# A change to a kernel

A Trainium2 kernel in Tile for eight cores. Each change is traced through the code before it is run; then its result is given, and at the end why.

## The inputs

From the reference program:

~~~python
kernel_name = 'mk_adaln_d1_jaxref_r8_443441'
~~~

The reference program's inputs, by name, type and shape, before any split over the cores:

~~~text
L0_attn_hidden_states: bfloat16 [8, 512, 128]
L0_attn_Wq: bfloat16 [128, 1024]
L0_attn_Wk: bfloat16 [128, 1024]
L0_attn_Wv: bfloat16 [128, 1024]
L0_attn_Wo: bfloat16 [1024, 128]
L0_attn_rel_bias: bfloat16 [32, 16]
L0_ffn_Wg: bfloat16 [8, 128]
L0_ffn_W1: bfloat16 [8, 352, 128]
L0_ffn_W2: bfloat16 [8, 352, 128]
L0_ffn_W3: bfloat16 [8, 128, 352]
L0_c: bfloat16 [8, 128]
L0_wmod: bfloat16 [128, 768]
~~~

## The kernel

This version passes the check below. Lines that stand in the diff are not repeated here, as marked.

~~~python
import numpy as np
from concourse import mybir
import concourse.bass as bass
F = mybir.dt.float32
FR = mybir.dt.float32r
BF = mybir.dt.bfloat16
U32 = mybir.dt.uint32
A = mybir.AluOpType
AF = mybir.ActivationFunctionType
AX = mybir.AxisListType
S, D, H, DK, E, HID = 512, 128, 16, 64, 8, 352
NB, MAXD = 32, 128
SHIFT = 20.0
NEARW = 308
GL = 435
def input_shard_spec():
    ax = ("core_a", "core_b", "hbm")
    return {"L0_attn_hidden_states": (ax, None, None), "L0_c": (ax, None)}
def _bucket(rp):
    rp = np.asarray(rp)
    nb = NB // 2
    ret = (rp > 0).astype(np.int32) * nb
    a = np.abs(rp)
    me = nb // 2
    f = np.maximum(a, 1).astype(np.float32)
    large = me + (np.log(f / np.float32(me)) / np.float32(np.log(MAXD / me)) * np.float32(nb - me)).astype(np.int32)
    large = np.minimum(large, nb - 1)
    return ret + np.where(a < me, a, large)
def _consts():
    n = np.arange(GL)
    oh = np.zeros((NB, GL), np.float32)
    oh[_bucket(217 - n), n] += 1.0
    oh[15] -= 1.0
    dl = np.zeros((NB, 128), np.float32)
    dl[31] += 1.0
    dl[15] -= 1.0
    rel = np.concatenate([oh, dl], 1)
    sel = np.zeros((E, E, 128), np.float32)
    for e in range(E):
        sel[e, e] = 1.0
    return rel, sel.reshape(E, E * 128), np.eye(128, dtype=np.float32)
def low_cols(j):
    return max(0, 128 * j - 90)
def near_end(j):
    return min(S, 128 * j + 218)
def kernel(tc, ins, outs):
    nc = tc.nc
    rel_np, sel_np, eye_np = _consts()
    rel_d = nc.inline_tensor(rel_np, name="c_rel")
    sel_d = nc.inline_tensor(sel_np, name="c_sel")
    eye_d = nc.inline_tensor(eye_np, name="c_eye")
    gscr = nc.dram_tensor("g_scratch", [H, GL], F)
    x_in, c_in = ins["L0_attn_hidden_states"], ins["L0_c"]
    PE, ACT, DVE, POOL = (
        mybir.EngineType.PE,
        mybir.EngineType.Activation,
        mybir.EngineType.DVE,
        mybir.EngineType.Pool,
# ... lines 59 to 70 stand in the diff
        nc.sync.dma_start(eye[:], eye_d[:, :])
        wmod_b = sb.tile([128, 768], BF, name="wmod_b")
        nc.scalar.dma_start(wmod_b[:], ins["L0_wmod"][:, :])
        wq = sb.tile([128, 1024], BF, name="wq")
        nc.sync.dma_start(wq[:], ins["L0_attn_Wq"][:, :])
        wkk = sb.tile([128, 1024], BF, name="wkk")
        nc.sync.dma_start(wkk[:], ins["L0_attn_Wk"][:, :])
        wv = sb.tile([128, 1024], BF, name="wv")
        nc.sync.dma_start(wv[:], ins["L0_attn_Wv"][:, :])
        relc = sb.tile([NB, GL + 128], F, name="relc")
        nc.gpsimd.dma_start(relc[:], rel_d[:, :])
        rb_b = sb.tile([NB, H], BF, name="rb_b")
        nc.gpsimd.dma_start(rb_b[:], ins["L0_attn_rel_bias"][:, :])
        shiftc = sb.tile([128, 1], F, name="shiftc")
# ... lines 85 to 94 stand in the diff
        ot = sb.tile([128, 8, S], FR, name="ot")
        x2 = sb.tile([128, 4, 128], F, name="x2")
        def layernorm(src, tag):
            st = wk.tile([128, 4, 6], F, name="st")
            mv = wk.tile([128, 4, 2], F, name="mv")
            for c in range(4):
                nc.vector.bn_stats(st[:, c, :], src[:, c, :])
                nc.vector.bn_aggr(mv[:, c, :], st[:, c, :])
            rs = wk.tile([128, 4], F, name="rs")
            nc.scalar.activation(rs[:], mv[:, :, 1], AF.Ln, bias=epsc[:, 0:1])
            rstd = wk.tile([128, 4], F, name="rstd")
            nc.scalar.activation(rstd[:], rs[:], AF.Exp, scale=-0.5)
            xh = wk.tile([128, 4, 128], F, name="xh")
            for c in range(4):
                nc.vector.tensor_scalar(xh[:, c, :], src[:, c, :], mv[:, c, 0:1], rstd[:, c : c + 1], op0=A.subtract, op1=A.mult)
            return xh
        xh = layernorm(x_b, "1")
        cf = wk.tile([128, 1], F, name="cf")
        nc.vector.tensor_copy(cf[:], c_b[:])
        e1 = wk.tile([128, 1], F, name="e1")
        ab = wk.tile([128, 1], F, name="ab")
        nc.vector.scalar_tensor_tensor(ab[:], cf[:], -1.0, cf[:], op0=A.mult, op1=A.max)
        nc.scalar.activation(e1[:], ab[:], AF.Exp, scale=-1.0)
        num = wk.tile([128, 1], F, name="num")
        ge = wk.tile([128, 1], F, name="ge")
        nc.vector.tensor_scalar(ge[:], cf[:], 0.0, None, op0=A.is_ge)
        om = wk.tile([128, 1], F, name="om")
        nc.vector.tensor_scalar(om[:], e1[:], -1.0, 1.0, op0=A.mult, op1=A.add)
        nc.vector.scalar_tensor_tensor(num[:], om[:], ge[:, 0:1], e1[:], op0=A.mult, op1=A.add)
        den = wk.tile([128, 1], F, name="den")
        nc.vector.tensor_scalar(den[:], e1[:], 1.0, None, op0=A.add)
        rden = wk.tile([128, 1], F, name="rden")
        nc.vector.reciprocal(rden[:], den[:])
        sc_ = wk.tile([128, 1], F, name="sc_")
# ... lines 129 to 150 stand in the diff
        )
        hh = sb.tile([128, S], BF, name="hh")
        hl = sb.tile([128, S], BF, name="hl")
        hhr = sb.tile([128, S], BF, name="hhr")
        hlr = sb.tile([128, S], BF, name="hlr")
# ... lines 156 to 165 stand in the diff
        nc.sync.dma_start(gscr[:, :], gsb[:])
# ... lines 167 to 174 stand in the diff
        gn_ = wk.tile([128, 2, 128], F, name="gn_")
        nc.vector.tensor_scalar(gn_[:], gpv, -1.0, 0.25, op0=A.mult, op1=A.max)
        ga_ = wk.tile([128, 2, 128], F, name="ga_")
        nc.vector.tensor_tensor(ga_[:], gn_[:], gpv, op=A.max)
        nc.vector.scalar_tensor_tensor(gB[:], sg2[:], -1.0, ga_[:], op0=A.add, op1=A.mult)
        def load_eb(i):
            t = ebp.tile([128, 2, NEARW], F, name="eb")
# ... lines 182 to 443 stand in the diff
~~~

## The check

Each version is built for the chip and then run in the instruction-level simulator with its race detector on. The run must end, and the outputs must be finite and agree with the reference within bounds. A version can fail by a data race, a semaphore race, a deadlock, NaN or inf, wrong values, a read of memory that it has not written, or a refusal by the build. The simulator fills memory that was never written with NaN and refuses most reads of bytes that still belong to an earlier tile. Tile gives a tile its slot at its first write; tiles of one tag take their slots in the order in which the code first writes them, while other ready work may be reordered; a deadlock over slots is found when the kernel is built. The race detector takes semaphore waits and drains, with what follows from them, as order. Queue order serves between TensorE's matmuls and transposes, except in the row-tile case below; on another engine it does not order a compute instruction's write after an earlier compute instruction's read, whatever the distance. It also counts as data races, when nothing orders them, two engines on one PSUM bank and 32-partition quadrant, reads included; two matmuls from different row tiles of one tiling mode into one bank and quadrant; and two Pool instructions in which different Q7 cores both read or both write the same 16 partitions, the cores being counted from each operand's start partition. A wait on an engine's compute instruction covers its earlier compute instructions. Most reads of SBUF or PSUM bytes last written under another tensor's name are refused, padding included.

## Change 1, to the kernel above

~~~diff
--- before.py
+++ after.py
@@ -59,12 +59,12 @@
     )
     with tc.sbuf_pool(name="sb", bufs=1) as sb, tc.sbuf_pool(name="wk", bufs=1) as wk, tc.sbuf_pool(
         name="nz", bufs=2
-    ) as nz, tc.sbuf_pool(name="fw", bufs=3) as fw, tc.psum_pool(
+    ) as nz, tc.sbuf_pool(name="fw", bufs=5) as fw, tc.psum_pool(
         name="ps", bufs=1
-    ) as ps, tc.sbuf_pool(name="ebp", bufs=3) as ebp, tc.sbuf_pool(name="pp", bufs=6) as pp:
+    ) as ps, tc.sbuf_pool(name="ebp", bufs=4) as ebp, tc.sbuf_pool(name="pp", bufs=5) as pp:
         nc.scalar.preload_act_table_set("natural_log_exp_and_others")
         x_b = sb.tile([128, 4, 128], BF, name="x_b")
-        nc.sync.dma_start(x_b[:], x_in[0].rearrange("(p c) d -> p c d", c=4))
+        nc.sync.dma_start(x_b[:].rearrange("p (h c) d -> p h c d", h=2), x_in[0].rearrange("(h p c) d -> p h c d", h=2, c=2))
         c_b = sb.tile([128, 1], BF, name="c_b")
         nc.scalar.dma_start(c_b[:], c_in[0:1, :].rearrange("o d -> d o"))
         eye = sb.tile([128, 128], F, name="eye")
@@ -85,10 +85,12 @@
         nc.vector.memset(shiftc[:], -SHIFT)
         epsc = sb.tile([128, 1], F, name="epsc")
         nc.vector.memset(epsc[:], 1e-5)
+        nhalf = sb.tile([128, 2], F, name="nhalf")
+        nc.vector.memset(nhalf[:], -0.5)
         vt = sb.tile([128, 4, 8, 3, 64], FR, name="vt")
         nc.gpsimd.memset(vt[:, :, :, 1, :].bitcast(F), 1.0)
-        iot = sb.tile([128, 4, E], F, name="iot")
-        nc.gpsimd.iota(iot[:], pattern=[[0, 4], [1, E]], base=0, channel_multiplier=0, allow_small_or_imprecise_dtypes=True)
+        iot = sb.tile([128, 2, E], F, name="iot")
+        nc.gpsimd.iota(iot[:], pattern=[[0, 2], [1, E]], base=0, channel_multiplier=0, allow_small_or_imprecise_dtypes=True)
         modv = sb.tile([128, 4], F, name="modv")
         gB = sb.tile([128, 2, 128], F, name="gB")
         clow = sb.tile([128, H], F, name="clow")
@@ -129,22 +131,29 @@
         nc.vector.tensor_mul(sc_[:], num[:], rden[:])
         sc = wk.tile([128, 1], F, name="sc")
         nc.vector.tensor_mul(sc[:], sc_[:], cf[:])
-        scB = wk.tile([128, 128], F, name="scB")
-        nc.vector.tensor_copy(scB[:], sc[:, 0:1].to_broadcast([128, 128]))
-        wmod = sb.tile([128, 768], F, name="wmod")
-        nc.gpsimd.tensor_copy(wmod[:], wmod_b[:])
+        scp = wk.tile([128, 3], BF, name="scp")
+        nc.vector.tensor_copy(scp[:, 0:1], sc[:])
+        scr1 = wk.tile([128, 1], F, name="scr1")
+        nc.vector.tensor_tensor(scr1[:], sc[:], scp[:, 0:1], op=A.subtract)
+        nc.vector.tensor_copy(scp[:, 1:2], scr1[:])
+        scr2 = wk.tile([128, 1], F, name="scr2")
+        nc.vector.tensor_tensor(scr2[:], scr1[:], scp[:, 1:2], op=A.subtract)
+        nc.vector.tensor_copy(scp[:, 2:3], scr2[:])
         mp = ps.tile([128, 512], F, name="mp", tag="m")
         for n, i in enumerate((0, 1, 3, 4)):
-            nc.tensor.matmul(mp[:, n : n + 1], wmod[:, i * 128 : (i + 1) * 128], sc[:], start=True, stop=True)
+            for k in range(3):
+                nc.tensor.matmul(
+                    mp[:, n : n + 1], wmod_b[:, i * 128 : (i + 1) * 128], scp[:, k : k + 1], start=(k == 0), stop=(k == 2)
+                )
         nc.vector.tensor_copy(modv[:], mp[:, 0:4])
         nc.vector.tensor_scalar(modv[:, 1:4:2], modv[:, 1:4:2], 1.0, None, op0=A.add)
-        hT = ps.tile([128, S], F, name="hT", tag="ao")
+        hT = ps.tile([128, S], F, name="hT", tag="g", bufs=3)
         for c in range(4):
             nc.tensor.transpose(hT[:, c * 128 : (c + 1) * 128], xh[:, c, :], eye[:])
         h32 = wk.tile([128, S], F, name="h32")
         nc.scalar.activation(
-            h32[:].rearrange("d (p c) -> d c p", c=4),
-            hT[:].rearrange("d (c p) -> d c p", c=4),
+            h32[:].rearrange("d (h p c) -> d h c p", h=2, c=2),
+            hT[:].rearrange("d (h c p) -> d h c p", h=2, c=2),
             AF.Identity,
             bias=modv[:, 0:1],
             scale=modv[:, 1:2],
@@ -156,10 +165,10 @@
         nc.vector.tensor_copy(hh[:], h32[:])
         nc.vector.tensor_tensor(hl[:], h32[:], hh[:], op=A.subtract)
         nc.scalar.copy(hhr[:], hh[:, ::-1])
-        nc.gpsimd.tensor_copy(hlr[:], hl[:, ::-1])
+        nc.vector.tensor_copy(hlr[:], hl[:, ::-1])
         rb = wk.tile([NB, H], F, name="rb")
         nc.gpsimd.tensor_copy(rb[:], rb_b[:])
-        gps = ps.tile([H, GL], F, name="gps", tag="ao")
+        gps = ps.tile([H, GL], F, name="gps", tag="g", bufs=3)
         nc.tensor.matmul(gps[:], rb[:], relc[:, 0:GL], start=True, stop=True)
         gsb = wk.tile([H, GL], F, name="gsb")
         nc.scalar.activation(gsb[:], gps[:], AF.Exp)
@@ -167,8 +176,18 @@
         mp2 = ps.tile([128, 512], F, name="mp2", tag="m")
         nc.tensor.matmul(mp2[:, 256:272], relc[:, GL : GL + 128], rb[:], start=True, stop=True)
         nc.vector.tensor_scalar(clow[:], mp2[:, 256:272], -SHIFT, None, op0=A.add)
+        scB = wk.tile([128, 3, 128], BF, name="scB")
+        for k in range(3):
+            nc.vector.tensor_copy(scB[:, k, :], scp[:, k : k + 1].to_broadcast([128, 128]))
         for n, i in enumerate((2, 5)):
-            nc.tensor.matmul(mp2[:, n * 128 : n * 128 + 128], scB[:], wmod[:, i * 128 : (i + 1) * 128], start=True, stop=True)
+            for k in range(3):
+                nc.tensor.matmul(
+                    mp2[:, n * 128 : n * 128 + 128],
+                    scB[:, k, :],
+                    wmod_b[:, i * 128 : (i + 1) * 128],
+                    start=(k == 0),
+                    stop=(k == 2),
+                )
         gpv = mp2[:, 0:256].rearrange("p (n d) -> p n d", n=2)
         sg2 = wk.tile([128, 2, 128], F, name="sg2")
         nc.vector.tensor_scalar(sg2[:], gpv, 0.0, 2.0, op0=A.is_ge, op1=A.mult)
@@ -182,262 +201,357 @@
             g0 = gscr[2 * i : 2 * i + 2, :]
             nc.sync.dma_start(t[:], bass.AP(tensor=g0.tensor, offset=g0.offset, ap=[[1, 128], [GL, 2], [1, NEARW]]))
             return t
-        ebs = {0: load_eb(0), 1: load_eb(1)}
+        ebs = {(0, 0): load_eb(0), (0, 1): load_eb(1)}
         wo_b = sb.tile([128, 8, 128], BF, name="wo_b")
         nc.sync.dma_start(wo_b[:], ins["L0_attn_Wo"].rearrange("(c p) d -> p c d", p=128))
         selr_f = sb.tile([E, E, 128], F, name="selr_f")
         nc.sync.dma_start(selr_f[:], sel_d.rearrange("a (b c) -> a b c", b=E))
         wg_b = sb.tile([E, 128], BF, name="wg_b")
         nc.sync.dma_start(wg_b[:], ins["L0_ffn_Wg"][:, :])
-        w3b = sb.tile([128, E, HID], BF, name="w3b")
-        nc.sync.dma_start(w3b[:], ins["L0_ffn_W3"].rearrange("e d h -> d e h"))
+        w3t = sb.tile([128, 3, E, 128], BF, name="w3t")
         w1t = sb.tile([128, E * HID], BF, name="w1t")
         w2t = sb.tile([128, E * HID], BF, name="w2t")
         nc.sync.dma_start_transpose(w1t[:], ins["L0_ffn_W1"].rearrange("e h d -> (e h) d"))
         nc.sync.dma_start_transpose(w2t[:], ins["L0_ffn_W2"].rearrange("e h d -> (e h) d"))
+        for u, h0 in enumerate((0, 128, 256)):
+            hs = min(128, HID - h0)
+            nc.sync.dma_start_transpose(
+                w3t[0:hs, u, :, :].rearrange("h e d -> h (e d)"),
+                ins["L0_ffn_W3"].rearrange("e d h -> (e d) h")[:, h0 : h0 + hs],
+            )
         wo_r = sb.tile([128, 8, 128], FR, name="wo_r")
         nc.gpsimd.tensor_copy(wo_r[:], wo_b[:])
         selr = sb.tile([E, E, 128], BF, name="selr")
-        eyeb = sb.tile([128, 128], BF, name="eyeb")
-        nc.gpsimd.tensor_copy(eyeb[:], eye[:])
+        wgf = wk.tile([E, 128], F, name="wgf")
+        nc.gpsimd.tensor_copy(wgf[:], wg_b[:])
         nc.gpsimd.tensor_copy(selr[:], selr_f[:])
         qk_hi = sb.tile([128, 8, 2, S], BF, name="qk_hi")
         qk_lo = sb.tile([128, 8, 2, S], BF, name="qk_lo")
-        tags = ["sp", "sp", "pv"]
-        nproj = [0]
-        def ptile():
-            t = tags[nproj[0] % 3]
-            nproj[0] += 1
-            return ps.tile([128, 2, S], F, name="prj", tag=t, bufs=2 if t == "sp" else 1)
-        with tc.manual_schedule(engines={PE}):
-            def proj_qk(i):
-                pj = ptile()
-                for m, (w, hs_) in enumerate(((wq, (hh, hl)), (wkk, (hhr, hlr)))):
-                    for n in range(2):
-                        nc.tensor.matmul(pj[:, m, :], w[:, i * 128 : (i + 1) * 128], hs_[n][:], start=(n == 0), stop=(n == 1))
-                nc.scalar.copy(qk_hi[:, i, :, :], pj[:])
-                nc.vector.tensor_tensor(qk_lo[:, i, :, :], pj[:], qk_hi[:, i, :, :], op=A.subtract)
-            def proj_v(j):
-                pj = ptile()
-                rev = slice((3 - j) * 128, (4 - j) * 128)
-                for half in range(2):
-                    for n, src in enumerate((hhr, hlr)):
+        NQ = S // 2
+        def gtile(shape, name, dt=F):
+            return ps.tile(shape, dt, name=name, tag="g", bufs=3)
+        def proj_qk(i):
+            for m, (w, hs_) in enumerate(((wq, (hh, hl)), (wkk, (hhr, hlr)))):
+                pj = gtile([128, S], "prj")
+                for n in range(2):
+                    nc.tensor.matmul(pj[:], w[:, i * 128 : (i + 1) * 128], hs_[n][:], start=(n == 0), stop=(n == 1))
+                nc.scalar.copy(qk_hi[:, i, m, :], pj[:])
+                nc.vector.tensor_tensor(qk_lo[:, i, m, :], pj[:], qk_hi[:, i, m, :], op=A.subtract)
+        def proj_v(j, half):
+            pj = gtile([128, S], "prv")
+            rev = slice((3 - j) * 128, (4 - j) * 128)
+            for n, src in enumerate((hhr, hlr)):
+                nc.tensor.matmul(pj[:], src[:, rev], wv[:, half * 512 : (half + 1) * 512], start=(n == 0), stop=(n == 1))
+            srcv = pj[:].rearrange("p (h u d) -> p h u d", u=2, d=64)
+            dst = vt[:, j, half * 4 : half * 4 + 4, 0:3:2, :]
+            if j % 2:
+                nc.vector.tensor_copy(dst, srcv)
+            else:
+                nc.scalar.copy(dst, srcv)
+        Ps, pvt, ozt = {}, {}, {}
+        JU = {0: ((0, 1), (2, 3)), 1: ((1, 2), (3, 0))}
+        def scores(s, u):
+            h, i = s
+            q0 = h * NQ
+            sp = ps.tile([128, 2, 2, NQ], F, name="sp", tag="sp", bufs=2)
+            P = pp.tile([128, 2, 2, NQ], FR, name="P")
+            for g, j in enumerate(JU[h][u]):
+                for n, (kk, qq) in enumerate(((qk_hi, qk_hi), (qk_lo, qk_hi), (qk_hi, qk_lo))):
+                    for a in range(2):
+                        r = slice(a * 64, a * 64 + 64)
                         nc.tensor.matmul(
-                            pj[:, half, :], src[:, rev], wv[:, half * 512 : (half + 1) * 512], start=(n == 0), stop=(n == 1)
+                            sp[:, a, g, :],
+                            kk[r, i, 1, (3 - j) * 128 : (4 - j) * 128],
+                            qq[r, i, 0, q0 : q0 + NQ],
+                            start=(n == 0 and g == 0),
+                            stop=(n == 2),
+                            skip_group_check=True,
                         )
-                src = pj[:].rearrange("p a (h u d) -> p (a h) u d", u=2, d=64)
-                if j % 2:
-                    nc.vector.tensor_copy(vt[:, j, :, 0:3:2, :], src)
-                else:
-                    nc.scalar.copy(vt[:, j, :, 0:3:2, :], src)
-            proj_qk(0)
-            for j in range(4):
-                proj_v(j)
-            for i in range(1, 8):
-                proj_qk(i)
-        Ps = {}
-        pvt = {}
-        ozt = {}
-        def scores(i, j):
-            sp = ps.tile([128, 2, S], F, name="sp", tag="sp", bufs=2)
-            hi, lo = qk_hi, qk_lo
-            for n, (kk, qq) in enumerate(((hi, hi), (lo, hi), (hi, lo))):
-                for a in range(2):
-                    r = slice(a * 64, a * 64 + 64)
-                    nc.tensor.matmul(
-                        sp[:, a, :],
-                        kk[r, i, 1, (3 - j) * 128 : (4 - j) * 128],
-                        qq[r, i, 0, :],
-                        start=(n == 0),
-                        stop=(n == 2),
+            if (h, u) == (1, 0):
+                nc.scalar.activation(P[:], sp[:], AF.Exp, bias=shiftc[:, 0:1], scale=0.25)
+            for g, j in enumerate(JU[h][u]):
+                lc = min(max(low_cols(j) - q0, 0), NQ)
+                ne = min(max(near_end(j) - q0, 0), NQ)
+                if (h, u) != (1, 0):
+                    for a in range(2):
+                        if lc:
+                            nc.scalar.activation(
+                                P[:, a, g, 0:lc],
+                                sp[:, a, g, 0:lc],
+                                AF.Exp,
+                                bias=clow[:, 2 * i + a : 2 * i + a + 1],
+                                scale=0.25,
+                            )
+                    if lc < NQ:
+                        nc.scalar.activation(
+                            P[:, :, g, lc:NQ], sp[:, :, g, lc:NQ], AF.Exp, bias=shiftc[:, 0:1], scale=0.25
+                        )
+                if ne > lc:
+                    m0 = q0 + lc - 128 * j + 90
+                    eng = nc.vector if (h, j) in ((0, 1), (1, 3)) else nc.gpsimd
+                    eng.tensor_tensor(
+                        P[:, :, g, lc:ne], P[:, :, g, lc:ne].bitcast(F), ebs[s][:, :, m0 : m0 + ne - lc], op=A.mult
                     )
-            P = pp.tile([128, 2, S], FR, name="P")
-            lc, ne = low_cols(j), near_end(j)
-            if lc:
-                for a in range(2):
-                    nc.scalar.activation(
-                        P[:, a, 0:lc], sp[:, a, 0:lc], AF.Exp, bias=clow[:, 2 * i + a : 2 * i + a + 1], scale=0.25
-                    )
-            nc.scalar.activation(P[:, :, lc:S], sp[:, :, lc:S], AF.Exp, bias=shiftc[:, 0:1], scale=0.25)
-            m0 = lc - 128 * j + 90
-            eng = nc.vector if j in (0, 3) else nc.gpsimd
-            eng.tensor_tensor(
-                P[:, :, lc:ne], P[:, :, lc:ne].bitcast(F), ebs[i][:, :, m0 : m0 + ne - lc], op=A.mult
-            )
-            Ps[i, j] = P
-        def pv(i, j):
-            if j == 0:
-                pvt[i] = ps.tile([128, 2, S], F, name="pv", tag="pv", bufs=1)
-            P = Ps.pop((i, j))
+            Ps[s, u] = P
+        def pv(s):
+            h, i = s
+            t = ps.tile([128, 2, NQ], F, name="pv", tag="m")
+            for u in range(2):
+                P = Ps.pop((s, u))
+                for g, j in enumerate(JU[h][u]):
+                    for a in range(2):
+                        nc.tensor.matmul(
+                            t[:, a, :],
+                            vt[:, j, i, a : a + 2, :].rearrange("p u d -> p (u d)"),
+                            P[:, a, g, :],
+                            start=(u == 0 and g == 0 and a == 0),
+                            stop=(u == 1 and g == 1),
+                            skip_group_check=True,
+                        )
+            pvt[s] = t
+        def evac(s):
+            t = pvt.pop(s)
+            oz = nz.tile([128, NQ], F, name="oz")
+            lnz = nz.tile([128, NQ], F, name="lnz")
             for a in range(2):
-                nc.tensor.matmul(pvt[i][:, a, :], vt[:, j, i, a : a + 2, :].rearrange("p u d -> p (u d)"), P[:, a, :], start=(j == 0), stop=(j == 3))
-            if j == 3:
-                oz = nz.tile([128, S], F, name="oz")
-                lnz = nz.tile([128, S], F, name="lnz")
-                for a in range(2):
-                    o, z = a * 64, 64 - a * 64
-                    nc.scalar.activation(lnz[o : o + 64, :], pvt[i][z : z + 64, a, :], AF.Ln)
-                    nc.vector.tensor_copy(oz[o : o + 64, :], pvt[i][o : o + 64, a, :])
-                ozt[i] = (oz, lnz)
-        def norm(i):
-            oz, rz = ozt.pop(i)
+                o, z = a * 64, 64 - a * 64
+                nc.scalar.activation(lnz[o : o + 64, :], t[z : z + 64, a, :], AF.Ln)
+                nc.vector.tensor_copy(oz[o : o + 64, :], t[o : o + 64, a, :])
+            ozt[s] = (oz, lnz)
+        def norm(s):
+            h, i = s
+            oz, rz = ozt.pop(s)
             nc.scalar.activation(rz[:], rz[:], AF.Exp, scale=-1.0)
             nc.vector.tensor_tensor(
-                ot[:, i, :].rearrange("k (c p) -> k p c", c=4),
-                oz[:].rearrange("k (p c) -> k p c", c=4),
-                rz[:].rearrange("k (p c) -> k p c", c=4),
+                ot[:, i, h * NQ : (h + 1) * NQ].rearrange("k (c p) -> k p c", c=2),
+                oz[:].rearrange("k (p c) -> k p c", c=2),
+                rz[:].rearrange("k (p c) -> k p c", c=2),
                 op=A.mult,
             )
-        ao = ps.tile([128, 4, 128], F, name="ao", tag="ao")
-        def wo_mm(i):
-            for c in range(4):
+        aos = {}
+        def wo_mm(h):
+            ao = gtile([128, 2, 128], "ao")
+            for i in range(8):
+                for c in range(2):
+                    nc.tensor.matmul(
+                        ao[:, c, :],
+                        ot[:, i, h * NQ + c * 128 : h * NQ + (c + 1) * 128],
+                        wo_r[:, i, :],
+                        start=(i == 0 and c == 0),
+                        stop=(i == 7),
+                        skip_group_check=True,
+                    )
+            aos[h] = ao
+        h2f = sb.tile([128, S], F, name="h2f")
+        h2b = sb.tile([128, S], BF, name="h2b")
+        wT = sb.tile([E, S], BF, name="wT")
+        wgT = wk.tile([128, E], F, name="wgT")
+        def wg_prep():
+            t = gtile([128, E], "wgp")
+            nc.tensor.transpose(t[:], wgf[:], eye[0:E, 0:E])
+            nc.vector.tensor_copy(wgT[:], t[:])
+        xh2s, h2ps, scss, wts = {}, {}, {}, {}
+        def ln2_a(h):
+            ao = aos.pop(h)
+            cs = slice(2 * h, 2 * h + 2)
+            tmp = nz.tile([128, 2, 128], F, name="tmp")
+            nc.vector.tensor_tensor(tmp[:], ao[:], gB[:, 0:1, :].to_broadcast([128, 2, 128]), op=A.mult)
+            nc.vector.tensor_tensor(x2[:, cs, :], tmp[:], x_b[:, cs, :], op=A.add)
+            st = nz.tile([128, 2, 6], F, name="st2")
+            mv = nz.tile([128, 2, 2], F, name="mv2")
+            for c in range(2):
+                nc.vector.bn_stats(st[:, c, :], x2[:, 2 * h + c, :])
+                nc.vector.bn_aggr(mv[:, c, :], st[:, c, :])
+            rs = nz.tile([128, 2], F, name="rs2")
+            nc.vector.tensor_scalar(rs[:], mv[:, :, 1], 1e-5, None, op0=A.add)
+            rstd = nz.tile([128, 2], F, name="rstd2")
+            nc.gpsimd.tensor_tensor(rstd[:], rs[:], nhalf[:], op=A.pow)
+            xh2 = nz.tile([128, 2, 128], F, name="xh2")
+            for c in range(2):
+                nc.vector.tensor_scalar(
+                    xh2[:, c, :], x2[:, 2 * h + c, :], mv[:, c, 0:1], rstd[:, c : c + 1], op0=A.subtract, op1=A.mult
+                )
+            xh2s[h] = xh2
+        def ln2_b(h):
+            xh2 = xh2s.pop(h)
+            t = gtile([128, NQ], "hT2")
+            for c in range(2):
+                nc.tensor.transpose(t[:, c * 128 : (c + 1) * 128], xh2[:, c, :], eye[:])
+            hs_ = slice(h * NQ, (h + 1) * NQ)
+            nc.vector.tensor_scalar(h2f[:, hs_], t[:], modv[:, 3:4], modv[:, 2:3], op0=A.mult, op1=A.add)
+            nc.vector.tensor_copy(h2b[:, hs_], h2f[:, hs_])
+        def router_a(h):
+            t = gtile([128, 2, E], "scp2")
+            for c in range(2):
                 nc.tensor.matmul(
-                    ao[:, c, :],
-                    ot[:, i, c * 128 : (c + 1) * 128],
-                    wo_r[:, i, :],
-                    start=(i == 0 and c == 0),
-                    stop=(i == 7),
-                    skip_group_check=True,
+                    t[:, c, :], h2f[:, h * NQ + c * 128 : h * NQ + (c + 1) * 128], wgT[:], start=True, stop=True
                 )
-        w3t = sb.tile([128, 24, 128], BF, name="w3t")
-        chunks = [(e, h0, min(128, HID - h0)) for e in range(E) for h0 in (0, 128, 256)]
-        def w3_group(g):
-            tp = ps.tile([128, 8, 128], BF, name="tp", tag="m")
-            for u in range(8):
-                e, h0, hs = chunks[g * 8 + u]
-                nc.tensor.transpose(tp[0:hs, u, :], w3b[:, e, h0 : h0 + hs], eyeb[:])
-            for u in range(8):
-                e, h0, hs = chunks[g * 8 + u]
-                nc.vector.tensor_copy(w3t[0:hs, g * 8 + u, :], tp[0:hs, u, :])
-        LAG = 2
-        with tc.manual_schedule(engines={PE, ACT, DVE}):
-            batches = [(i, h) for i in range(8) for h in range(2)]
-            for b in range(16 + LAG):
-                if b < 16:
-                    i, h = batches[b]
-                    if h == 0 and i + 2 < 8:
-                        ebs[i + 2] = load_eb(i + 2)
-                    scores(i, 2 * h)
-                    scores(i, 2 * h + 1)
-                if b >= LAG:
-                    i, h = batches[b - LAG]
-                    pv(i, 2 * h)
-                    pv(i, 2 * h + 1)
-                    if h == 0 and i >= 1:
-                        norm(i - 1)
-                    if h == 1 and i >= 1:
-                        wo_mm(i - 1)
-                    if h == 1 and i in (3, 4, 5):
-                        w3_group(i - 3)
-            norm(7)
-            wo_mm(7)
-        dums = wk.tile([128, 1], F, name="dums")
-        nc.scalar.activation(dums[:], epsc[:], AF.Silu)
-        tmp = wk.tile([128, 4, 128], F, name="tmp", tag="tt")
-        nc.vector.tensor_tensor(tmp[:], ao[:], gB[:, 0:1, :].to_broadcast([128, 4, 128]), op=A.mult)
-        nc.vector.tensor_tensor(x2[:], tmp[:], x_b[:], op=A.add)
-        xh2 = layernorm(x2, "2")
-        hT2 = ps.tile([128, S], F, name="hT2", tag="m")
-        for c in range(4):
-            nc.tensor.transpose(hT2[:, c * 128 : (c + 1) * 128], xh2[:, c, :], eye[:])
-        h2f = sb.tile([128, S], F, name="h2f")
-        nc.scalar.activation(h2f[:], hT2[:], AF.Identity, bias=modv[:, 2:3], scale=modv[:, 3:4])
-        h2b = sb.tile([128, S], BF, name="h2b")
-        nc.vector.tensor_copy(h2b[:], h2f[:])
-        rt = ps.tile([128, 512], F, name="rt", tag="ao")
-        wgf = wk.tile([E, 128], F, name="wgf")
-        nc.gpsimd.tensor_copy(wgf[:], wg_b[:])
-        nc.tensor.transpose(rt[:, 64 : 64 + E], wgf[:], eye[0:E, 0:E])
-        wgT = wk.tile([128, E], F, name="wgT")
-        nc.vector.tensor_copy(wgT[:], rt[:, 64 : 64 + E])
-        scp = rt[:, 0:32].rearrange("p (c e) -> p c e", c=4)
-        for c in range(4):
-            nc.tensor.matmul(scp[:, c, :], h2f[:, c * 128 : (c + 1) * 128], wgT[:], start=True, stop=True)
-        scs = wk.tile([128, 4, E], F, name="scs")
-        nc.vector.tensor_copy(scs[:], scp)
-        m8 = wk.tile([128, 4, 8], F, name="m8")
-        i8 = wk.tile([128, 4, 8], U32, name="i8")
-        for c in range(4):
-            nc.vector.max(m8[:, c, :], scs[:, c, :])
-            nc.vector.max_index(i8[:, c, :], m8[:, c, :], scs[:, c, :])
-        idf = wk.tile([128, 4, 2], F, name="idf")
-        nc.vector.tensor_copy(idf[:], i8[:, :, 0:2])
-        mk0 = wk.tile([128, 4, E], F, name="mk0")
-        mk1 = wk.tile([128, 4, E], F, name="mk1")
-        nc.vector.tensor_tensor(mk0[:], iot[:], idf[:, :, 0:1].to_broadcast([128, 4, E]), op=A.is_equal)
-        nc.vector.tensor_tensor(mk1[:], iot[:], idf[:, :, 1:2].to_broadcast([128, 4, E]), op=A.is_equal)
-        mk = wk.tile([128, 4, E], F, name="mk")
-        nc.vector.tensor_tensor(mk[:], mk0[:], mk1[:], op=A.add)
-        wt = wk.tile([128, 4, E], F, name="wt")
-        nc.vector.tensor_tensor(wt[:], mk[:], scs[:], op=A.mult)
-        wtp = ps.tile([E, S], F, name="wtp", tag="m")
-        for c in range(4):
-            nc.tensor.transpose(wtp[:, c * 128 : (c + 1) * 128], wt[:, c, :], eye[:])
-        wT = sb.tile([E, S], BF, name="wT")
-        nc.vector.tensor_copy(wT[:], wtp[:])
-        y = ps.tile([128, 4, 128], F, name="y", tag="ao")
-        gus, xws, acts = {}, {}, {}
-        def gate(ci):
-            e, h0, hs = chunks[ci]
+            scs = nz.tile([128, 2, E], F, name="scs")
+            nc.vector.tensor_copy(scs[:], t[:])
+            m8 = nz.tile([128, 2, 8], F, name="m8")
+            i8 = nz.tile([128, 2, 8], U32, name="i8")
+            for c in range(2):
+                nc.vector.max(m8[:, c, :], scs[:, c, :])
+                nc.vector.max_index(i8[:, c, :], m8[:, c, :], scs[:, c, :])
+            idf = nz.tile([128, 2, 2], F, name="idf")
+            nc.vector.tensor_copy(idf[:], i8[:, :, 0:2])
+            mk0 = nz.tile([128, 2, E], F, name="mk0")
+            mk1 = nz.tile([128, 2, E], F, name="mk1")
+            nc.vector.tensor_tensor(mk0[:], iot[:], idf[:, :, 0:1].to_broadcast([128, 2, E]), op=A.is_equal)
+            nc.vector.tensor_tensor(mk1[:], iot[:], idf[:, :, 1:2].to_broadcast([128, 2, E]), op=A.is_equal)
+            mk = nz.tile([128, 2, E], F, name="mk")
+            nc.vector.tensor_tensor(mk[:], mk0[:], mk1[:], op=A.add)
+            wt = nz.tile([128, 2, E], F, name="wt")
+            nc.vector.tensor_tensor(wt[:], mk[:], scs[:], op=A.mult)
+            wts[h] = wt
+        def router_b(h):
+            wt = wts.pop(h)
+            t = gtile([E, NQ], "wtp")
+            for c in range(2):
+                nc.tensor.transpose(t[:, c * 128 : (c + 1) * 128], wt[:, c, :], eye[:])
+            nc.vector.tensor_copy(wT[:, h * NQ : (h + 1) * NQ], t[:])
+        chunks = [(e, u, h0, min(128, HID - h0)) for e in range(E) for u, h0 in enumerate((0, 128, 256))]
+        gus, sgs, xws, acts, ys = {}, {}, {}, {}, {}
+        def gate(h, ci):
+            e, u, h0, hs = chunks[ci]
             col = e * HID + h0
-            t = tags[ci % 3]
-            gu = ps.tile([128, 2, S], F, name="gu", tag=t, bufs=2 if t == "sp" else 1)
-            nc.tensor.matmul(gu[0:hs, 0, :], w1t[:, col : col + hs], h2b[:], start=True, stop=True)
-            sg = fw.tile([128, S], BF, name="sg")
-            nc.scalar.activation(sg[0:hs, :], gu[0:hs, 0, :], AF.Silu)
-            gus[ci] = (gu, sg)
-        def wbx(e):
-            wb = ps.tile([128, S], F, name="wb", tag="m")
-            nc.tensor.matmul(wb[:], selr[:, e, :], wT[:], start=True, stop=True)
-            wbs = fw.tile([128, S], BF, name="wbs")
+            if ci % 2 == 0:
+                gus[h, ci // 2] = ps.tile([128, 2, 2, NQ], F, name="gu", tag="sp", bufs=2)
+            gu = gus[h, ci // 2]
+            nc.tensor.matmul(
+                gu[0:hs, 0, ci % 2, :],
+                w1t[:, col : col + hs],
+                h2b[:, h * NQ : (h + 1) * NQ],
+                start=True,
+                stop=True,
+                skip_group_check=True,
+            )
+            sg = fw.tile([128, NQ], BF, name="sg")
+            nc.scalar.activation(sg[0:hs, :], gu[0:hs, 0, ci % 2, :], AF.Silu)
+            sgs[h, ci] = sg
+        def wbx(h, e):
+            wb = gtile([128, NQ], "wb")
+            nc.tensor.matmul(wb[:], selr[:, e, :], wT[:, h * NQ : (h + 1) * NQ], start=True, stop=True)
+            wbs = fw.tile([128, NQ], BF, name="wbs")
             nc.scalar.copy(wbs[:], wb[:])
-            xw = fw.tile([128, S], BF, name="xw")
-            nc.gpsimd.tensor_tensor(xw[:], wbs[:], h2b[:], op=A.mult)
-            xws[e] = xw
-        def upm(ci):
-            e, h0, hs = chunks[ci]
+            xw = fw.tile([128, NQ], BF, name="xw")
+            nc.gpsimd.tensor_tensor(xw[:], wbs[:], h2b[:, h * NQ : (h + 1) * NQ], op=A.mult)
+            xws[h, e] = xw
+        def upm(h, ci):
+            e, u, h0, hs = chunks[ci]
             col = e * HID + h0
-            gu, sg = gus.pop(ci)
-            nc.tensor.matmul(gu[0:hs, 1, :], w2t[:, col : col + hs], xws[e][:], start=True, stop=True)
-            act = fw.tile([128, S], BF, name="act")
-            nc.vector.tensor_tensor(act[0:hs, :], gu[0:hs, 1, :], sg[0:hs, :], op=A.mult)
-            acts[ci] = act
-        def ymm(ci):
-            e, h0, hs = chunks[ci]
-            act = acts.pop(ci)
-            for c in range(4):
+            gu, sg = gus[h, ci // 2], sgs.pop((h, ci))
+            nc.tensor.matmul(
+                gu[0:hs, 1, ci % 2, :],
+                w2t[:, col : col + hs],
+                xws[h, e][:],
+                start=True,
+                stop=True,
+                skip_group_check=True,
+            )
+            act = fw.tile([128, NQ], BF, name="act")
+            nc.vector.tensor_tensor(act[0:hs, :], gu[0:hs, 1, ci % 2, :], sg[0:hs, :], op=A.mult)
+            acts[h, ci] = act
+        def ymm(h, ci):
+            e, u, h0, hs = chunks[ci]
+            if ci == 0:
+                ys[h] = ps.tile([128, 2, 128], F, name="y", tag="m")
+            act = acts.pop((h, ci))
+            for c in range(2):
                 nc.tensor.matmul(
-                    y[:, c, :],
+                    ys[h][:, c, :],
                     act[0:hs, c * 128 : (c + 1) * 128],
-                    w3t[0:hs, ci, :],
+                    w3t[0:hs, u, e, :],
                     start=(ci == 0 and c == 0),
                     stop=(ci == 23),
                     skip_group_check=True,
                 )
-        with tc.manual_schedule(engines={PE, ACT, DVE, POOL}):
-            gate(0)
-            gate(1)
-            wbx(0)
-            wbx(1)
-            for ci in range(24):
-                if ci % 3 == 0 and ci and ci // 3 + 1 < E:
-                    wbx(ci // 3 + 1)
-                if ci + 2 < 24:
-                    gate(ci + 2)
-                upm(ci)
-                if ci >= 2:
-                    ymm(ci - 2)
-            ymm(22)
-            ymm(23)
-        t2 = wk.tile([128, 4, 128], F, name="t2", tag="tt")
-        nc.vector.tensor_tensor(t2[:], y[:], gB[:, 1:2, :].to_broadcast([128, 4, 128]), op=A.mult)
-        mine = sb.tile([128, 4, 128], BF, name="mine")
-        nc.vector.tensor_tensor(mine[:], t2[:], x2[:], op=A.add)
-        every = sb.tile([128, 8, 512], BF, name="every")
-        with tc.collective(replica_groups=[list(range(8))], shared_outs=[every[:]], sems=1) as cc:
-            (recv,) = cc.sems
-            cc.remote_dma_broadcast_einops(
-                every[:], mine[:].rearrange("p c d -> p (c d)"), remote_sem=recv, repeat="R p f -> S p R f"
+        mine = sb.tile([128, 2, 2, 128], BF, name="mine")
+        def ffn_step(h, k):
+            if k == 0:
+                gate(h, 0)
+                gate(h, 1)
+                wbx(h, 0)
+                wbx(h, 1)
+            if k % 3 == 0 and k and k // 3 + 1 < E:
+                wbx(h, k // 3 + 1)
+            if k + 2 < 24:
+                gate(h, k + 2)
+            if k < 24:
+                upm(h, k)
+            if k >= 2:
+                ymm(h, k - 2)
+        def finish_half(h):
+            y = ys.pop(h)
+            t2 = nz.tile([128, 2, 128], F, name="t2")
+            nc.vector.tensor_tensor(t2[:], y[:], gB[:, 1:2, :].to_broadcast([128, 2, 128]), op=A.mult)
+            nc.vector.tensor_tensor(mine[:, h, :, :], t2[:], x2[:, 2 * h : 2 * h + 2, :], op=A.add)
+        every = [sb.tile([128, 8, 256], BF, name=f"every{h}") for h in range(2)]
+        def exchange(h):
+            with tc.collective(replica_groups=[list(range(8))], shared_outs=[every[h][:]], sems=1) as cc:
+                (recv,) = cc.sems
+                cc.remote_dma_broadcast_einops(
+                    every[h][:],
+                    mine[:, h, :, :].rearrange("p c d -> p (c d)"),
+                    remote_sem=recv,
+                    repeat="R p f -> S p R f",
+                )
+                cc.wait_inc(recv, 16, acquire=[every[h][:]])
+            nc.sync.dma_start(
+                outs[0][:, h * NQ : (h + 1) * NQ, :].rearrange("r (p c) d -> p r (c d)", c=2), every[h][:]
             )
-            cc.wait_inc(recv, 16, acquire=[every[:]])
-        nc.sync.dma_start(outs[0].rearrange("r (p c) d -> p r (c d)", c=4), every[:])
+        SL = [(h, i) for h in range(2) for i in range(8)]
+        with tc.manual_schedule(engines={PE, ACT}):
+            proj_qk(0)
+            proj_qk(1)
+            for j in range(4):
+                proj_v(j, 0)
+            for n in range(17):
+                s = SL[n] if n < 16 else None
+                ps_ = SL[n - 1] if n >= 1 else None
+                if s and n + 2 < 16:
+                    ebs[SL[n + 2]] = load_eb(SL[n + 2][1])
+                if s:
+                    scores(s, 0)
+                    scores(s, 1)
+                if n < 6:
+                    proj_qk(n + 2)
+                if n in (1, 2):
+                    proj_v(2 * n - 2, 1)
+                    proj_v(2 * n - 1, 1)
+                if ps_:
+                    pv(ps_)
+                    evac(ps_)
+                    norm(ps_)
+                if n == 5:
+                    wg_prep()
+                if n == 9:
+                    wo_mm(0)
+                    ln2_a(0)
+                if n == 10:
+                    ln2_b(0)
+                if n == 11:
+                    router_a(0)
+                if n == 12:
+                    router_b(0)
+        dums = wk.tile([128, 1], F, name="dums")
+        with tc.manual_schedule(engines={PE, ACT}):
+            nc.scalar.activation(dums[:], ot[:, 7, NQ : NQ + 1].bitcast(F), AF.Silu)
+            for k in range(26):
+                ffn_step(0, k)
+                if k == 2:
+                    wo_mm(1)
+                    ln2_a(1)
+                if k == 8:
+                    ln2_b(1)
+                if k == 12:
+                    router_a(1)
+                if k == 17:
+                    router_b(1)
+            finish_half(0)
+        exchange(0)
+        with tc.manual_schedule(engines={PE, ACT}):
+            for k in range(26):
+                ffn_step(1, k)
+            finish_half(1)
+        exchange(1)
~~~

### Trace

1. The hunks in order.
- Pools: `fw` 3→5, `ebp` 3→4, `pp` 6→5. `x_b` is loaded by halves of 256 tokens.
- `nhalf` is added; `iot` shrinks to two columns.
- `scp`, three bf16 parts of `sc`, replaces the fp32 `sc`, and `wmod_b` the fp32 modulation weights. `hT` and `gps` move to PSUM tag `g`, bufs 3.
- `hlr` moves to the Vector engine; `scB` becomes [128,3,128] bf16.
- W3 comes by three `dma_start_transpose` calls into `w3t`; the PE transposes and `eyeb` go.
- Attention, LN2, router and FFN are split into halves `h`; tags are `sp`, `m`, `g`.
- One collective becomes two, into `every[0]` and `every[1]`.

2. PSUM space. `sp` is 2·2·256·4 = 4096 bytes, two banks, with bufs 2: four banks. `g` has three slots of one bank and `m` has one. The total is 8, and tags `ao` and the two-bank `pv` are gone. It fits exactly.

3. SBUF space. `sb` comes to about 135,968 bytes (`qk_hi/lo` 32,768, `vt` 24,576, `ot` 16,384, `w1t/w2t` 11,264, `every` 8,192). `wk` is about 11,040, `nz` 2·5,760, `fw` 5·2,048, `ebp` 4·2,464, `pp` 5·4,096. The sum is about 199,100 of about 212,800 bytes, so there is room.

4. Token order. `x_b[p, 2h+c]` holds token 256h+2p+c. `hT` column (2h+c)·128+p is written to `h32` as "(h p c)", which restores natural order. `norm` writes `ot` as c·128+p per half, and the output uses "r (p c) d" with c=2 at offset `h * NQ`. These agree.

5. Modulation. Does `start=(k == 0)` for n=1 destroy n=0's sum in `mp`? The Trainium skill's PSUM page says that `first_mm` clears bits over the bank and leaves the data; n=0's three matmuls are already finished. The three bf16 residuals keep nearly all of fp32 `sc`, and `wmod_b` was bf16 already, so values hold. `mp2` columns 256:272 are likewise a finished group.

6. Bits in `scores`. `start=(n == 0 and g == 0)` clears bank a. At g=1, n=0 there is no start, but those columns' bits are clear, so it overwrites, and n=1,2 add. Row tile a=0 writes bank 0 and a=1 writes bank 1, never one bank from both. In `pv` only u=0,g=0,a=0 starts; the a=1 columns follow with clear bits and overwrite. `wo_mm` and `ymm` follow the same pattern, with c=0 first. No sum is lost.

7. Bias windows. With h=0: j=0 has lc 0, ne 218, m0 90, ending at 308; j=1 lc 38, ne 256, m0 0, width 218; j=2 lc 166, width 90, m0 0; j=3 lc 256, no multiply. With h=1: j=1 lc 0, ne 90, m0 218, ending at 308; j=2 m0 90, ending at 308; j=3 lc 38, m0 0, width 218; j=0 ne 0. No read passes `NEARW` = 308. The single activation at `(h, u) == (1, 0)` covers j=1,2, whose lc is 0, so the `shiftc` bias is right. Every column of `P` is written: j=3 at h=0 by `clow` alone over 0:256.

8. Producers before readers. `proj_qk(n + 2)` at trip n precedes the scores of trip n+2. `proj_v(j, 1)` for j 0..3 runs at n=1,2, and head pair 4 is first consumed by `pv` at n=5. `wo_mm(0)` at n=9 needs `norm` of (0,7), traced at n=8. Half 1's last norm is at n=16, before `wo_mm(1)`. `wT` half 0 is made at n=12 and half 1 at k=17 of the first FFN; both precede their readers.

9. Slots against PE and ACT order. Two `P` tiles are written per trip; after scores n, the tiles of n-1 and n are live: 4 of 5. The second tile of n+1 needs a slot of n-1, and `pv(n-1)` stands earlier on PE. `ebp`: trips n, n+1, n+2 are live, 3 of 4. `m`: `pv(n)` waits on `evac(n-1)`, whose Ln and copy are traced earlier. Could ACT wait on a later PE instruction? Its order is exps n, projection copies, Ln n-1, norm; each producer on PE stands before the PE instructions that need the result. No cycle.

10. FFN slots. Trip k=0: gate 0,1 in pair 0, gate 2 opens pair 1, upm 0. At k=2 gate 4 wants pair 0's slot, whose last reads belong to upm 0,1 at k=0,1. At k=12, gate 14 opens pair 7 and needs pair 5's slot (ci 10,11), finished at k=11. At the end, `ymm(22)` and `ymm(23)` run at k=24,25. `sg` and `act` have at most three live of five; `xw` has at most two. `g` tiles `ao`, `hT2`, `scp2`, `wtp` interleave with `wb`, each read by operations traced straight after it. `ys[1]` waits only for `finish_half(0)`.

11. Bank sharing. `gu` bank 0 holds gates of even and odd ci, so PE writes the odd one while ACT may read the even one. Is that unordered? Tile adds waits between engines in one bank of one tensor, so it costs time only. A start for the odd gate clears bits, and the even one is a single finished matmul.

12. W3. Source "(e d) h" is [1024, hs] with row pitch 352; destination `w3t[0:hs, u]` is [hs, 1024]. For u=2, hs=96, and partitions 96:128 stay unwritten; `ymm` reads `w3t[0:hs, u, e, :]` only. The dtype is bf16, 96 and 128 are multiples of 16, and the destination offset of 2048·u bytes is 32-byte aligned. The 96-column piece is narrower than 128; the Trainium skill's DMA page says that such an input can fall back to a rearranged pattern that works inefficiently. Even at one element each, 98,304 descriptors over 16 engines are 6,144 each, under 65,535. The exact check of the builder is not printed, so some refusal risk stays. Transposes on one queue form one stream.

13. LN2. `nc.gpsimd.tensor_tensor(rstd[:], rs[:], nhalf[:], op=A.pow)` has SBUF operands, all [128,2] and written. (var+1e-5)^-0.5 is the wanted value. The Trainium skill does not say whether Pool takes `pow` here, a second residual risk. `modv[:, 3:4]` multiplies and `modv[:, 2:3]` adds, as the removed activation did. No GpSimd operand is in PSUM.

14. Exchange. Each half has its own `every[h]`, its own collective and `recv`; the broadcast form and the count of 16 are per collective. `mine[:, 0]` is read by the send while the Vector engine later writes `mine[:, 1]`, which are disjoint bytes. Half 0's send does not depend on half 1's exchange, so the wait for half 0 closes no cycle with it. `dums` reads `ot[:, 7, 256]`, written by the last norm.

15. Weighing. No fault was traced. The riskiest new access is the narrow transpose into `w3t[0:96, 2]`, closed by matching `[0:hs]` reads and the fallback for narrow inputs. Next is `pow` on Pool. If either bites, it should be a build refusal. The forecast is that the version passes.

Verdict before the run: it passes the check (chance of passing: 77 in 100).

### Result

The version passed the check.

## Why change 1 passed

A near version read memory that it had not written, or went out of bounds:

~~~text
concourse.bass_interp.WorkerFailure: Worker process crashed during simulation: 1 (exit code 1), 2 (exit code 1), 3 (exit code 1), 4 (exit code 1), 5 (exit code 1), 6 (exit code 1), 7 (exit code 1), 8 (exit code 1)
Worker 1 raised RuntimeError: Attempt to read data for psum tensor gu_1398 (id: 85) accessed memory that's potentially conflicting with
- sp_1321 (line 256, id: 79)
(The other workers' errors are in this exception's `raised`, and on stderr.)
~~~

From that version to this one:

~~~diff
--- before.py
+++ after.py
@@ -423,5 +423,5 @@
                 w1t[:, col : col + hs],
                 h2b[:, h * NQ : (h + 1) * NQ],
-                start=(ci % 2 == 0),
+                start=True,
                 stop=True,
                 skip_group_check=True,
@@ -446,5 +446,5 @@
                 w2t[:, col : col + hs],
                 xws[h, e][:],
-                start=(ci % 2 == 0),
+                start=True,
                 stop=True,
                 skip_group_check=True,
~~~

The easiest place to break is the gate/up tile `gu`, which takes a `tag="sp"` slot that a scores tile `sp` held before and packs two chunks into each bank: `gu[0:hs, 0, ci % 2, :]` and `gu[0:hs, 1, ci % 2, :]`. `start=True` on every matmul, in `gate` and in `upm`, keeps it right. Each chunk is one finished matmul, so it must overwrite, and its columns must become `gu`'s own.

The near version differs only in `start=(ci % 2 == 0)`. There the odd chunk relied on bits that the even chunk's start had cleared. An even chunk may write fewer partitions than the odd one that follows: ci 2 has hs = 96, ci 3 has hs = 128. Per the Trainium skill's PSUM page, a start clears only the quadrants written, so partitions 96 to 127 keep the set bits left by `sp`, and the odd matmul adds onto `sp`'s old scores. The message, from the run, refuses just such an access: `gu_1398` conflicting with `sp_1321`. The message does not give the chunk, but the code leaves only ci 2 and 3: of the two `gu` tiles that take a slot straight after an `sp` tile, the first holds two chunks of 128 partitions, and only the second puts a 128-partition chunk behind a 96-partition one.

The added start clears the bank's bits but not its data, and the even chunk is already complete, so nothing is lost.

On a chip. No chip run of this version is shown, and a pass in the simulator leaves that open.

The trace in hindsight. Step 11 came nearest: it saw that a start on the odd gate is harmless because the even chunk is a finished matmul. It did not ask why that start is needed, namely that the even chunk of a pair can cover 96 partitions and the odd one 128 in a reused `sp` slot. Step 6 says `pv`, `wo_mm` and `ymm` follow the shared-start pattern; those tiles write 128 partitions each time, so that holds. Step 9's "4 of 5" is right: after scores n the two `P` tiles of n-1 and the two of n are live, the first `P` of n+1 takes the fifth slot, and the second waits for `pv(n-1)`, which stands earlier on PE. The pass settles the doubts on the 96-column transpose in step 12 and `pow` on Pool in step 13.

To carry over. When matmul outputs of different partition counts share a PSUM bank in a reused slot, check that each one's start covers every quadrant it writes; a start on a narrower neighbour leaves old bits set.
